# A change to a kernel

A Trainium2 kernel in Tile. Each change is traced through the code before it is run; then its result is given, and at the end why.

## The inputs

From the reference program:

~~~python
kernel_name = 'mk_flamingo_gated_d1_seqx_r4_439fe1'
~~~

The reference program's inputs, by name, type and shape:

~~~text
x: float32 [8, 256, 512]
ctx_2048: float32 [8, 256, 512]
g_xattn: float32 [1]
g_ffn: float32 [1]
L0_xattn_Wq: float32 [1024, 512]
L0_xattn_Wk: float32 [512, 128]
L0_xattn_Wv: float32 [512, 128]
L0_xattn_Wsk: float32 [512, 128]
L0_xattn_Wsv: float32 [512, 128]
L0_xattn_Wo: float32 [512, 512]
L0_ffn_w_router: float32 [512, 128]
L0_ffn_w_gate: float32 [512, 2048]
L0_ffn_w_up: float32 [512, 2048]
L0_ffn_w_down: float32 [256, 512]
L0_ffn_amplitudes: float32 [128, 8, 2]
L0_ffn_expert_scale: float32 [128]
L0_ffn_shared_w_gate: float32 [512, 512]
L0_ffn_shared_w_up: float32 [512, 512]
L0_ffn_shared_w_down: float32 [512, 512]
~~~

## The kernel

This version passes the check below. Parts that the changes do not touch are left out, as marked.

~~~python
from contextlib import ExitStack
from math import prod
import concourse.bass as bass
import concourse.tile as tile
from concourse import mybir
from concourse._compat import with_exitstack
from concourse.masks import make_identity
F32 = mybir.dt.float32
I32 = mybir.dt.int32
AF = mybir.ActivationFunctionType
ALU = mybir.AluOpType
AX = mybir.AxisListType
P = 128
B, T, HID = 8, 256, 512
NT = T // P
NC = HID // P
H, HK, D = 32, 8, 16
G = H // HK
NPAIR = HK // 2
Q = 32
NB = T // Q
NW = 3
WIN = 64
COLS = 2 * NW * Q
NK, I = 8, 256
E, TOPK = 128, 4
SI = 512
NSI = SI // P
LN_EPS, EPS = 1e-5, 1e-8
MASKED = 1e32
# ... lines 31 to 54 left out
):
    nc = tc.nc
    const = ctx.enter_context(tc.tile_pool(name="const", bufs=1))
    one = ctx.enter_context(tc.tile_pool(name="one", bufs=1))
    two = ctx.enter_context(tc.tile_pool(name="two", bufs=2))
    three = ctx.enter_context(tc.tile_pool(name="three", bufs=3))
    four = ctx.enter_context(tc.tile_pool(name="four", bufs=4))
    small = ctx.enter_context(tc.tile_pool(name="small", bufs=4))
    PS = bass.MemoryType.PSUM
    ps_sc = ctx.enter_context(tc.tile_pool(name="ps_sc", bufs=4, space=PS))
    ps_one = ctx.enter_context(tc.tile_pool(name="ps_one", bufs=1, space=PS))
    ps_gu = ctx.enter_context(tc.tile_pool(name="ps_gu", bufs=1, space=PS))
    sums = ctx.enter_context(
        tc.tile_pool(name="sums", bufs=1, space=bass.MemoryType.DRAM)
    )
    turns = [0]
    def next_bank(name):
        turns[0] += 1
        return ps_gu.tile([P, 2, T], F32, tag=f"gu{turns[0] % 3}", name=name)
    def other_bank(n, name):
        return ps_gu.tile([P, 2 * T], F32, tag=f"gu{n}", name=name)
# ... lines 76 to 78 left out
    GAP = 0.007
    def hold():
        me = object()
        queue.append(me)
        while queue[0] is not me or now[0] < given[0] + GAP:
            yield 0.4
    def give():
        queue.pop(0)
        given[0] = now[0]
    loaded = {}
    def load(b):
        xt = three.tile([P, NT, HID], F32, tag="x", name=f"x_{b}")
        nc.sync.dma_start(xt, x[b].rearrange("(t p) d -> p t d", p=P))
        return xt
    def load_context(b):
        ctT = one.tile([P, NC, T], F32, tag="shT" if b == 1 else "ctT", name=f"ctT_{b}")
        nc.sync.dma_start(ctT, context_t[b].rearrange("(c p) t -> p c t", p=P))
        return ctT
    def weight(src, rows, cols, name, eng):
        t = const.tile([P, rows // P, cols], F32, tag=name, name=name)
        eng.dma_start(t, src.rearrange("(c p) n -> p c n", p=P))
        return t
    x_0 = three.tile([P, NT, HID], F32, tag="x", name="x_0")
# ... lines 102 to 106 left out
    wq_sb = const.tile([P, 2 * NC, HID], F32, tag="wq", name="wq")
    for half, eng in enumerate((nc.scalar, nc.sync)):
# ... lines 109 to 117 left out
    ident = const.tile([P, P], F32, tag="ident", name="ident")
    make_identity(nc, ident)
    neghalf = const.tile([P, NT], F32, tag="neghalf", name="neghalf")
    nc.gpsimd.memset(neghalf, -0.5)
    def norm(xt, tiles, name):
        n = len(tiles)
        stats = small.tile([P, NT, 6], F32, tag="stats", name=f"st_{name}")
        mv = small.tile([P, NT, 2], F32, tag="mv", name=f"mv_{name}")
# ... lines 126 to 128 left out
        veps = small.tile([P, NT], F32, tag="veps", name=f"ve_{name}")
        nc.vector.tensor_scalar(veps[:, :n], mv[:, :n, 1], LN_EPS, None, op0=ALU.add)
        rstd = small.tile([P, NT], F32, tag="rstd", name=f"rs_{name}")
        nc.gpsimd.tensor_tensor(rstd[:, :n], veps[:, :n], neghalf[:, :n], ALU.pow)
        def normed():
            xns = []
            for j, t in enumerate(tiles):
                xn = two.tile([P, HID], F32, tag="xn", name=f"xn_{name}_{t}")
                nc.vector.tensor_scalar(
                    xn, xt[:, t, :], mv[:, j, 0:1], rstd[:, j : j + 1],
                    op0=ALU.subtract, op1=ALU.mult,
                )
                xns.append(xn)
            return xns
        return normed
    def transposed(dst, src, t, name, bank):
        pt = bank([P, NC, P], f"tr_{name}_{t}")
        for c in range(NC):
            nc.tensor.transpose(pt[:, c, :], src[:, c * P : (c + 1) * P], ident)
        return lambda: nc.scalar.copy(dst[:, :, t * P : (t + 1) * P], pt)
    first_normed = [norm(loaded[0][0], [t], f"a0_{t}")()[0] for t in range(NT)]
    rows_i = const.tile([P, 1], I32, tag="rows_i", name="rows_i")
    nc.gpsimd.iota(rows_i, pattern=[[0, 1]], base=0, channel_multiplier=1)
    odd_i = const.tile([P, 1], I32, tag="odd_i", name="odd_i")
# ... lines 153 to 155 left out
    kmask = const.tile([P, 2], F32, tag="kmask", name="kmask")
    nc.vector.tensor_copy(kmask[:, 1:2], odd_i)
    nc.vector.tensor_scalar(
        kmask[:, 0:1], kmask[:, 1:2], -1.0, 1.0, op0=ALU.mult, op1=ALU.add
    )
    dist = three.tile([P, NPAIR, COLS], F32, tag="pr", name="dist")[:, 0, : NW * Q]
    slope = const.tile([P, 1], F32, tag="slope", name="slope")
    for g in range(G):
        d = dist[g * Q : (g + 1) * Q, :]
        nc.gpsimd.iota(
            d, pattern=[[-1, NW * Q]], base=WIN, channel_multiplier=1,
            allow_small_or_imprecise_dtypes=True,
        )
        nc.gpsimd.affine_select(
# ... lines 170 to 177 left out
    nbias = const.tile([P, HK, NW * Q], F32, tag="nbias", name="nbias")
    for kv in range(HK):
        nc.gpsimd.tensor_scalar(
            nbias[:, kv], dist, slope, 2.0 ** (-8.0 * G * kv / H), op0=ALU.mult, op1=ALU.mult
        )
    vpad = const.tile([P, NT * 2, (2 * HK + 1) * D], F32, tag="vpad", name="vpad")
    nc.gpsimd.memset(vpad.rearrange("p a n -> p (a n)"), 0.0)
    vbd = const.tile([P, P // Q, NT * 2, HK, 2 * D], F32, tag="vbd", name="vbd")
    gates = const.tile([P, 2], F32, tag="gates", name="gates")
    tg = const.tile([P, 2], F32, tag="tg", name="tg")
    wo_sb = const.tile([P, 2, 2, HID], F32, tag="wo", name="wo")
    mix = const.tile([E, NK], F32, tag="mix", name="mix")
    later = {}
    def other_weights():
        nc.sync.dma_start(gates[:, 0:1], g_xattn.partition_broadcast(P))
        nc.sync.dma_start(gates[:, 1:2], g_ffn.partition_broadcast(P))
        wo_v = wo.rearrange("(c kg r) n -> c r kg n", c=4, kg=4)
        for c in range(4):
            nc.sync.dma_start(
                wo_sb[c * 32 : (c + 1) * 32].rearrange("r kh gp n -> r (kh gp) n"), wo_v[c]
            )
        amp = const.tile([E, NK, 2], F32, tag="amp", name="amp")
        nc.sync.dma_start(amp, amplitudes)
        escale = const.tile([E, 1], F32, tag="escale", name="escale")
        nc.sync.dma_start(escale, expert_scale.rearrange("(e o) -> e o", o=1))
        later["wr"] = weight(w_router, HID, E, "wr", nc.sync)
        return amp, escale
    def first_weights():
        for k in (2, 3, 0, 1):
            for g in range(1, 5):
                load_gu(k, g)
            if k == 2:
                yield 1.0
                later["wd"] = weight(w_down, I, HID, "wd", nc.sync)
                later["sd"] = weight(sw_down[SI // 2 :], SI // 2, HID, "sd", nc.sync)
            if k == 3:
                yield 2.0
                yield from first_sums(2)
                yield 1.0
                yield from first_sums(3)
        yield 3.0
        yield from first_sums(0)
        yield 1.0
        yield from first_sums(1)
    def first_sums(k):
        sub(k, 1, nc.gpsimd)
        yield 1.0
        sub(k, 3, nc.gpsimd)
        keep(k, 1)
        yield 1.0
        sub(k, 2)
        keep(k, 3)
        yield 1.0
        sub(k, 4)
        keep(k, 2)
        yield 1.0
        keep(k, 4)
        summed.add(k)
    def coefficients(amp, escale):
        nc.scalar.activation(tg, gates, AF.Tanh)
        psq = const.tile([E, NK, 2], F32, tag="psq", name="psq")
        nc.gpsimd.tensor_tensor(psq, amp, amp, ALU.mult)
        nc.gpsimd.tensor_tensor(mix, psq[:, :, 0], psq[:, :, 1], ALU.add)
        msum = const.tile([E, 1], F32, tag="msum", name="msum")
        nc.vector.tensor_reduce(msum, mix, AX.X, ALU.add)
        nc.vector.tensor_scalar(msum, msum, EPS, None, op0=ALU.add)
        mrec = const.tile([E, 1], F32, tag="mrec", name="mrec")
        nc.vector.reciprocal(mrec, msum)
        nc.vector.tensor_scalar(mix, mix, mrec, escale, op0=ALU.mult, op1=ALU.mult)
        nc.vector.tensor_scalar(mix, mix, 0.5, None, op0=ALU.mult)
    wgu = {}
    PIECES = NK + 2
    HALF = HID // 2
    scratch = {
        (k, g): sums.tile([P, 2, I], F32, tag=f"s{k}_{g}", name=f"s{k}_{g}")
        for k in range(NK)
        for g in range(1, 5)
    }
    summed = set()
    def load_gu(i, g):
        b, k = divmod(i, PIECES)
        if b >= B or (k >= NK and g > 2):
            return
        wgu[i, g] = ts = [
            two.tile([P, 2, I], F32, tag=f"w{g}{j}", name=f"w{g}{j}_{i}")
            for j in range(1 if g == 3 else 2)
        ]
        if k >= NK:
            for half in range(2):
                nc.sync.dma_start(ts[half], (sw_gate if g == 1 else sw_up)[k - NK, half])
            return
        if g != 3 or k not in summed:
            nc.sync.dma_start(ts[0], (w_gate, w_gate, w_up, w_up)[g - 1][k, int(g in (2, 4))])
        if k in summed:
            nc.sync.dma_start(ts[-1], scratch[k, g])
    def load_down(b, ic):
        wgu[b, "sd", ic] = t = two.tile([P, 2, I], F32, tag="w30", name=f"sd_{b}_{ic}")
        nc.sync.dma_start(t.rearrange("p c n -> p (c n)"), sw_down[ic * P : (ic + 1) * P, :])
    def after(i, g):
        b, k = divmod(i, PIECES)
        if g < 3:
            load_gu(i + 2, g)
        elif k < NK - 2:
            load_gu(i + 2, g)
        elif g == 3:
            load_down(b, k - (NK - 2))
        else:
            load_gu((b + 1) * PIECES + k - NK + 2, g)
    AFTER, BEFORE = 1.8, 0.8
    projected = {}
    ready = set()
    def project_first():
        xt, ctT = loaded[0]
        xnT = two.tile([P, NC, T], F32, tag="xo", name="xnT_0")
        kT = two.tile([P, 2, 2, T], F32, tag="kT", name="kT_0")
        qT = two.tile([P, NB, G, Q], F32, tag="qT", name="qT_0")
        tiles = [slice(t * P, (t + 1) * P) for t in range(NT)]
        def early(name, parts):
            bank = ps_sc.tile([P, 512], F32, tag="sc", name=name)
            return bank.rearrange("p (a n) -> p a n", a=parts)
        def keys(pk, s, cols):
            w_sb, src = ((wsk_sb, ctT), (wk_sb, xnT))[s]
            for c in range(NC):
                nc.tensor.matmul(
                    pk[:, s, cols], lhsT=w_sb[:, c, :], rhs=src[:, c, cols],
                    start=(c == 0), stop=(c == NC - 1),
                )
        def put_keys(pk, s, cols):
            for par in range(2):
                nc.scalar.activation(
                    kT[:, par, s, cols], pk[:, s, cols], AF.Copy, scale=kmask[:, par : par + 1]
                )
        def queries(pq, g, cols, cs):
            for c in cs:
                nc.tensor.matmul(
                    pq, lhsT=wq_sb[:, c, g * P : (g + 1) * P],
                    rhs=(ctT if c < NC else xnT)[:, c % NC, cols],
                    start=(c == 0), stop=(c == 2 * NC - 1),
                )
        def put_queries(pq, g, t):
            blocks = slice(t * NB // NT, (t + 1) * NB // NT)
            nc.scalar.activation(
                qT[:, blocks, g, :], pq.rearrange("p (b q) -> p b q", q=Q), AF.Copy, scale=-0.25
            )
        pk = early("pk_0", 2)
        keys(pk, 0, slice(0, T))
        pqs = [next_bank(f"pq_0_{g}")[:, 0, :P] for g in range(G - 1)]
        pqs.append(ps_one.tile([P, P], F32, tag="one", name="pq_0_3"))
        for g in range(G):
            queries(pqs[g], g, tiles[0], range(NC))
        put_keys(pk, 0, slice(0, T))
        transposed(xnT, first_normed[0], 0, "x0", lambda shape, name: early(name, NC))()
        keys(pk, 1, tiles[0])
# ... lines 331 to 337 left out
        evict = transposed(
            xnT, first_normed[1], 1, "x0",
            lambda shape, name: next_bank(name).rearrange("p t (a n) -> p (t a) n", n=P),
        )
        yield 0.5
        evict()
        pk = next_bank("pk_0_1")
        keys(pk, 1, tiles[1])
        yield 0.6
        put_keys(pk, 1, tiles[1])
        pv = next_bank("pv_0").rearrange("p t (s n) -> p t s n", s=2)
        for t in range(NT):
            for s, (w_sb, src) in enumerate(((wsv_sb, ctT), (wv_sb, xnT))):
# ... lines 351 to 364 left out
    def diagonals(qd, eng):
        for g in range(G):
            at = D * (1 - g % 2)
            eng.dma_start(
                vbd[g * Q : (g + 1) * Q, qd].rearrange("p a k r -> p a (k r)"),
                vpad[qd * Q : (qd + 1) * Q, :, at : at + 2 * HK * D],
            )
    def put_values(pv):
        nc.scalar.copy(
            vpad[:, :, D:].rearrange("p a (k r) -> p a k r", r=2 * D)[:, :, :, :D],
            pv.rearrange("p t s (k d) -> p (t s) k d", d=D),
        )
    def project(b):
        def own():
            yield from hold()
        def bank(shape, name):
            return ps_one.tile(shape, F32, tag="one", name=name)
# ... lines 382 to 392 left out
        xnT = two.tile([P, NC, T], F32, tag="xo", name=f"xnT_{b}")
# ... lines 394 to 400 left out
        kT = two.tile([P, 2, 2, T], F32, tag="kT", name=f"kT_{b}")
        yield from own()
        pk = bank([P, 2, T], f"pk_{b}")
        for s, (w_sb, src) in enumerate(((wsk_sb, ctT), (wk_sb, xnT))):
# ... lines 405 to 417 left out
        qT = two.tile([P, NB, G, Q], F32, tag="qT", name=f"qT_{b}")
# ... lines 419 to 448 left out
    def attention(b):
# ... lines 450 to 452 left out
        oT = two.tile([P, 2, 2, T], F32, tag="xo", name=f"oT_{b}")
# ... lines 454 to 459 left out
        def seen(row, qb):
            return row.rearrange("p (s k) -> p s k", s=2)[:, :, max(0, NW - 1 - qb) * Q :]
        taken = [0]
        def bank(name):
            taken[0] += 1
            if b == 0 and taken[0] > 4 * NPAIR and taken[0] % 6 < 2:
                return other_bank(taken[0] % 6, name)
            return ps_sc.tile([P, 2 * COLS + P], F32, tag="sc", name=name)
# ... lines 468 to 497 left out
        def exponentials():
            for part, nmax, den in exps:
                nc.scalar.activation(
                    part, part, AF.Exp, bias=nmax, scale=-1.0, accum_out=den
                )
            exps.clear()
        exps = []
        def divide(i, j, pr, den):
            rden = small.tile([P, NPAIR], F32, tag="rden", name=f"rd_{b}_{i}_{j}")
            nc.vector.reciprocal(rden, den)
            for p in range(NPAIR):
                part = seen(pr[:, p, :], groups[i][1] + j)
                nc.gpsimd.tensor_scalar(
                    part, part, rden[:, p : p + 1], 1.0, op0=ALU.mult, op1=ALU.mult
                )
        def turn(u, pr, pt):
            qb = groups[u // 2][1] + u % 2
            lo = max(0, NW - 1 - qb) * Q
            nc.vector.transpose(
                pt[:, u % 4].rearrange("p c (s k) -> p (c s) k", s=2)[:, :, lo:],
                pr.rearrange("p c (s k) -> p (c s) k", s=2)[:, :, lo:],
            )
        def values(m, s, pt, scs):
            par, qb0 = groups[2 * m]
            kbs = range(max(0, qb0 - NW + 1), qb0 + P // Q)
            for kb in kbs:
                lo, hi = max(kb, qb0) - qb0, min(kb + NW - qb0, P // Q)
                for c in range(NPAIR):
                    for gp in range(2):
# ... lines 527 to 532 left out
                        )
                        nc.tensor.matmul(
                            scs[gp][
                                32 * c : 32 * (c + 1), 2 * COLS + lo * Q : 2 * COLS + hi * Q
# ... lines 537 to 540 left out
                            rhs=moving,
                            start=(kb == kbs[0] and s == 0),
                            stop=(kb == kbs[-1] and s == 1),
                            skip_group_check=True,
                        )
        def take(m, scs):
            par, qb0 = groups[2 * m]
            for gp in range(2):
                nc.scalar.copy(
                    oT[:, gp, par, qb0 * Q : qb0 * Q + P], scs[gp][:, 2 * COLS :]
                )
        n = len(groups)
        prs, dens, pts = {}, {}, {}
        for u in range(2 * n + 4):
            i, j = divmod(u, 2)
            m = i // 2 - 1 if i >= 3 and i % 2 else None
            if j == 0:
                if i < n:
                    scs = score(i)
                elif m is not None:
                    scs = [bank(f"sc_{b}_{i}_{p}") for p in range(2)]
            if m is not None:
                values(m, j, pts[m], scs)
            exponentials()
            if i < n:
                prs[u] = three.tile([P, NPAIR, COLS], F32, tag="pr", name=f"pr_{b}_{u}")
                nmax = small.tile([P, NPAIR], F32, tag="nmax", name=f"nm_{b}_{u}")
                dens[u] = small.tile([P, NPAIR], F32, tag="den", name=f"dn_{b}_{u}")
            yield 1.0
            for step, ps in enumerate(((2,), (3,), (0, 1))):
                if b > 0 and u in (1, 2) and step < 2:
                    diagonals(2 * (u - 1) + step, nc.sync)
                exponentials()
                for p in ps:
                    if i < n:
                        soften(i, j, p, scs, prs[u], nmax, dens[u])
                if step == (0 if b > 0 else 1) and 0 <= u - 1 < 2 * n:
                    divide((u - 1) // 2, (u - 1) % 2, prs[u - 1], dens.pop(u - 1))
                if step == (1 if b > 0 else 2) and 0 <= u - 2 < 2 * n:
                    k = (u - 2) // 4
                    if (u - 2) % 4 == 0:
                        pts[k] = two.tile(
                            [P, P // Q, NPAIR, COLS], F32, tag="pt", name=f"pt_{b}_{k}"
                        )
                    turn(u - 2, prs.pop(u - 2), pts[k])
                if step == 1 and j == 1 and m is not None:
                    take(m, scs)
                    if m == n // 4 - 1:
                        start(tail(b, 0, oT), 0.30 if b > 0 else 0.22, total=37.0)
                if u < 2 * n + 2:
                    yield 1.0 if i < n else 0.8
        start(tail(b, 1, oT), 0.31 if b > 0 else 0.16, total=37.0)
        yield 0.1
    hTs, coef, turned = {}, {}, set()
    sides = {}
    def token_sums(b, hT):
        sT = one.tile([P, NC, T], F32, tag="sT", name=f"sT_{b}").rearrange(
            "p s (c n) -> p s c n", n=P
        )
        a11, a12 = hT[:, : NC // 2, :P], hT[:, NC // 2 :, :P]
        a21, a22 = hT[:, : NC // 2, P:], hT[:, NC // 2 :, P:]
        nc.vector.tensor_add(sT[:, 0], a21, a22)
        nc.vector.tensor_sub(sT[:, 1], sT[:, 0], a11)
        nc.vector.tensor_sub(sT[:, 2], a11, a21)
        nc.vector.tensor_sub(sT[:, 3], a12, sT[:, 1])
        return sT
    def tail(b, t, oT):
        mine = []
        def take_bank():
            mine.append(b > 0 or "fed" in ready)
            if mine[-1]:
                yield from hold()
        def give_bank():
            if mine[-1]:
                give()
        def bank(shape, name):
            if mine[-1]:
                return ps_one.tile(shape, F32, tag="one", name=name)
            flat = other_bank(2 - 2 * t, name)[:, : prod(shape[1:])]
            return flat.rearrange("p (a n) -> p a n", a=shape[1]) if len(shape) == 3 else flat
        n = f"{b}_{t}"
        xt, _ = loaded[b]
        yield 2.0
        while t > 0 and (b, t - 1) not in turned:
            yield 0.4
        yield from take_bank()
        po = bank([P, HID], f"po_{n}")
        for ch in range(4):
            nc.tensor.matmul(
                po, lhsT=oT[:, ch // 2, ch % 2, t * P : (t + 1) * P],
                rhs=wo_sb[:, ch % 2, ch // 2, :], start=(ch == 0), stop=(ch == 3),
            )
        yield 4.5
        nc.vector.scalar_tensor_tensor(
            out=xt[:, t, :], in0=po, scalar=tg[:, 0:1], in1=xt[:, t, :],
            op0=ALU.mult, op1=ALU.add,
        )
        give_bank()
# ... lines 639 to 642 left out
        if t == 0:
            hTs[b] = two.tile([P, NC, T], F32, tag="hT", name=f"hT_{b}")
        hT = hTs[b]
        yield from take_bank()
        evict = transposed(hT, xn, t, f"f{b}", bank)
        yield 2.5
        evict()
        give_bank()
        yield 2.5
        turned.add((b, t))
        if t == NT - 1:
            sides[b] = token_sums(b, hT)
        yield from take_bank()
        pl = bank([P, E], f"pl_{n}")
        for c in range(NC):
            nc.tensor.matmul(
                pl, lhsT=hT[:, c, t * P : (t + 1) * P], rhs=later["wr"][:, c, :],
                start=(c == 0), stop=(c == NC - 1),
            )
        yield 3.5
        nmax = small.tile([P, 1], F32, tag="rnm", name=f"rnm_{n}")
        nc.vector.tensor_reduce(nmax, pl, AX.X, ALU.max, negate=True)
        prob = one.tile([P, E + 4], F32, tag="prob", name=f"prob_{n}")
        nc.gpsimd.memset(prob[:, E:], -1.0)
        den = small.tile([P, 1], F32, tag="rdn", name=f"rdn_{n}")
# ... lines 668 to 670 left out
        rden = small.tile([P, 1], F32, tag="rrd", name=f"rrd_{n}")
        nc.vector.reciprocal(rden, den)
        nc.vector.tensor_scalar(prob[:, :E], prob[:, :E], rden, None, op0=ALU.mult)
        top = small.tile([P, 8], F32, tag="top", name=f"top_{n}")
        nc.vector.max(out=top, in_=prob[:, :E])
        tsum = small.tile([P, 1], F32, tag="tsum", name=f"tsum_{n}")
        nc.vector.tensor_reduce(tsum, top[:, :TOPK], AX.X, ALU.add)
        nc.vector.memset(top[:, TOPK:], -1.0)
        rest = one.tile([P, E + 4], F32, tag="rest", name=f"rest_{n}")
        nc.vector.match_replace(out=rest, in_to_replace=top, in_values=prob, imm_value=0.0)
        sel = rest[:, :E]
        nc.vector.tensor_sub(sel, prob[:, :E], sel)
        nc.vector.tensor_scalar(tsum, tsum, EPS, None, op0=ALU.add)
        rts = small.tile([P, 1], F32, tag="rts", name=f"rts_{n}")
        nc.vector.reciprocal(rts, tsum)
        yield 4.0
        yield from take_bank()
        pst = bank([P, P], f"pst_{n}")
        nc.tensor.transpose(pst, sel, ident)
        yield 2.5
        selT = one.tile([P, P], F32, tag="selT", name=f"selT_{n}")
        nc.scalar.copy(selT, pst)
        give_bank()
        yield 1.5
        yield from take_bank()
        pc = bank([P, NK], f"pc_{n}")
        nc.tensor.matmul(pc, lhsT=selT, rhs=mix, start=True, stop=True)
        yield 2.5
        cf = small.tile([P, NK], F32, tag="cf", name=f"cf_{n}")
        nc.vector.tensor_scalar(cf, pc, rts, None, op0=ALU.mult)
        give_bank()
        coef[b, t] = cf
        yield 0.0
    def sub(k, which, eng=None):
        (b11, t1), (b21, t2), (b12,), (b22, t4) = (wgu[k, g] for g in range(1, 5))
        out, one, other = {
            1: (t1, b12, b11), 2: (t2, b22, t1), 3: (b12, b22, b12), 4: (t4, b21, t2)
        }[which]
        (eng or (nc.vector if which in (1, 3) else nc.gpsimd)).tensor_sub(out, one, other)
    def keep(k, *groups):
        for g in groups:
            nc.sync.dma_start(scratch[k, g], wgu[k, g][-1])
    stored = set()
    def tanh(gate, name):
        th = four.tile([P, I], F32, tag="th", name=name)
        nc.scalar.activation(th, gate, AF.Tanh, scale=0.5)
        return th
    def silu2(th, gate):
        nc.vector.scalar_tensor_tensor(
            out=th, in0=th, scalar=1.0, in1=gate, op0=ALU.add, op1=ALU.mult
        )
    def feed_forward(b):
        while b > 0 and b - 1 not in stored:
            yield 0.2
        while b not in sides:
            yield 0.2
        ready.add("fed")
        hT = hTs[b]
        xt, _ = loaded[b]
        mixed = [one.tile([P, I], F32, tag=f"mixed{t}", name=f"mixed_{b}_{t}") for t in range(NT)]
        ths = {}
        sT = sides.pop(b)
        lower, upper = range(NC // 2), range(NC // 2, NC)
        sides_of = {
            1: [hT[:, c, :P] for c in lower],
            2: [hT[:, c, :P] for c in upper],
            3: [sT[:, 3, c, :] for c in lower],
            4: [hT[:, c, P:] for c in upper],
            5: [sT[:, 0, c, :] for c in lower],
            6: [sT[:, 1, c, :] for c in lower],
            7: [sT[:, 2, c, :] for c in lower],
        }
        weights_of = {1: (1, 0), 5: (1, 1), 2: (2, 0), 6: (2, 1), 7: (3, 0), 3: (4, 0), 4: (4, 1)}
        def block(k, m, dst, first=False):
            g, j = weights_of[m]
            w = wgu[b * PIECES + k, g][j]
            for c in range(NC // 2):
                nc.tensor.matmul(
                    dst, lhsT=sides_of[m][c], rhs=w[:, c, :],
                    start=(first and c == 0), stop=(c == NC // 2 - 1), skip_group_check=True,
                )
        odd, even, tiles = {}, {}, {}
        def tmp(pool, tag, k):
            t = tiles[tag, k] = pool.tile([P, I], F32, tag=tag, name=f"{tag}_{b}_{k}")
            return t
        def one_and_five(k):
            odd[k] = next_bank(f"m15_{b}_{k}")
            block(k, 1, odd[k][:, 0, :], first=True)
            block(k, 5, odd[k][:, 1, :])
            after(b * PIECES + k, 1)
        def keep_one_and_five(k):
            nc.scalar.copy(tmp(two, "u", k), odd[k][:, 0, :])
            nc.scalar.copy(tmp(two, "m5", k), odd[k][:, 1, :])
        def seven_and_six(k):
            even[k] = next_bank(f"m76_{b}_{k}")
            block(k, 7, even[k][:, 0, :], first=True)
            block(k, 6, even[k][:, 1, :])
            after(b * PIECES + k, 3)
        def keep_seven(k):
            u, m7 = tiles["u", k], tmp(two, "m7", k)
            nc.scalar.copy(m7, even[k][:, 0, :])
            yield 0.6
            nc.vector.tensor_add(u, u, even[k][:, 1, :])
            nc.gpsimd.tensor_add(m7, m7, u)
            nc.gpsimd.tensor_add(m7, m7, tiles.pop(("m5", k)))
        def two_and_three(k):
            block(k, 2, odd[k][:, 0, :])
            block(k, 3, odd[k][:, 1, :])
            after(b * PIECES + k, 2)
        def first_tile(k):
            bank = odd.pop(k)
            nc.vector.tensor_add(tmp(one, "up0", k), tiles["u", k], bank[:, 1, :])
            th = tanh(bank[:, 0, :], f"th_{b}_0_{k}")
            yield 0.6
            silu2(th, bank[:, 0, :])
            ths[k, 0] = th
        def four(k):
            block(k, 4, even[k][:, 0, :])
            after(b * PIECES + k, 4)
        def second_gate(k):
            gate = tmp(one, "gate1", k)
            nc.vector.tensor_add(gate, tiles.pop(("u", k)), even.pop(k)[:, 0, :])
            yield 0.5
            th = tanh(gate, f"th_{b}_1_{k}")
            yield 0.6
            silu2(th, gate)
            ths[k, 1] = th
        def mix_product(k, t):
            th, up = ths.pop((k, t)), tiles.pop(("m7" if t else "up0", k))
            nc.vector.scalar_tensor_tensor(
                out=th if k else mixed[t], in0=th, scalar=coef[b, t][:, k : k + 1], in1=up,
                op0=ALU.mult, op1=ALU.mult,
            )
            if k:
                nc.gpsimd.tensor_add(mixed[t], mixed[t], th)
        for k in range(NK):
            late = b == 0 and k > 3
            more = b == 0 and 3 < k + 1 < NK
            one_and_five(k)
            if late:
                keep(k, 3)
            if k:
                yield from first_tile(k - 1)
            yield 1.13 if k else 1.73
            if k:
                four(k - 1)
            keep_one_and_five(k)
            if k:
                mix_product(k - 1, 0)
                yield 0.86
            if late:
                keep(k, 2)
            seven_and_six(k)
            if k:
                yield from second_gate(k - 1)
            if more:
                sub(k + 1, 1)
            yield 0.63 if k else 1.73
            if late:
                keep(k, 4)
                summed.add(k)
            two_and_three(k)
            if k:
                mix_product(k - 1, 1)
            yield from keep_seven(k)
            if more:
                sub(k + 1, 3)
                sub(k + 1, 2)
                sub(k + 1, 4)
            yield 1.13
            if more:
                keep(k + 1, 1)
        i = b * PIECES + NK
        shT = one.tile([P, NSI, T], F32, tag="shT", name=f"shT_{b}")
        def act(ic, pg):
            th = tanh(pg[:, 0, :], f"sth_{b}_{ic}")
            yield 0.7
            silu2(th, pg[:, 0, :])
            nc.vector.scalar_tensor_tensor(
                out=shT[:, ic, :], in0=th, scalar=0.5, in1=pg[:, 1, :],
                op0=ALU.mult, op1=ALU.mult,
            )
        last = None
        for ic in range(NSI):
            pg = next_bank(f"ps_{b}_{ic}")
            for j in range(2):
                w = wgu[i + ic // 2, j + 1]
                for c in range(NC):
                    nc.tensor.matmul(
                        pg[:, j, :], lhsT=w[c // 2][:, c % 2, ic % 2 * P : (ic % 2 + 1) * P],
                        rhs=hT[:, c, :], start=(c == 0), stop=(c == NC - 1),
                    )
                if ic == 0:
                    if j == 0:
                        yield from first_tile(NK - 1)
                        yield 1.13
                        four(NK - 1)
                        mix_product(NK - 1, 0)
                        yield 0.86
                    else:
                        yield from second_gate(NK - 1)
                        yield 0.63
            if ic % 2:
                for g in range(1, 3):
                    after(i + ic // 2, g)
            cost = 3.46 if ic > 0 else 0.0
            if last is not None:
                yield from act(*last)
                cost -= 0.7
            last = ic, pg
            if ic == 1:
                mix_product(NK - 1, 1)
            yield cost
            if ic == 2:
                pm = next_bank(f"pm_{b}").rearrange("p t (j n) -> p t j n", j=2)
                for t in range(NT):
                    for j in range(2):
                        nc.tensor.transpose(
                            pm[:, t, j, :], mixed[t][:, j * P : (j + 1) * P], ident
                        )
        mT = one.tile([P, NT, 2, P], F32, tag="mT", name=f"mT_{b}")
        nc.scalar.copy(mT, pm)
        late = act(*last)
        down = [wgu[b, "sd", ic].rearrange("p c n -> p (c n)") for ic in range(NSI // 2)]
        down += [later["sd"][:, ic, :] for ic in range(NSI // 2)]
        pds = []
        for t in range(NT):
            po = next_bank(f"pd_{b}_{t}").rearrange("p a n -> p (a n)")
            pds.append(po)
            for ic in range(NSI // 2):
                nc.tensor.matmul(
                    po, lhsT=shT[:, ic, t * P : (t + 1) * P], rhs=down[ic],
                    start=(ic == 0), stop=False,
                )
        for k in range(2):
            load_gu((b + 1) * PIECES + k, 3)
        cost = 3.46
        for step in late:
            yield step
            cost -= step
        yield cost
        for t, po in enumerate(pds):
            inner = [(mT[:, t, j, :], later["wd"][:, j, :]) for j in range(2)]
            inner += [
                (shT[:, ic, t * P : (t + 1) * P], down[ic]) for ic in range(NSI // 2, NSI)
            ]
            for j, (lhsT, rhs) in enumerate(inner):
                nc.tensor.matmul(po, lhsT=lhsT, rhs=rhs, start=False, stop=(j == len(inner) - 1))
            yield 3.46
            nc.vector.scalar_tensor_tensor(
                out=xt[:, t, :], in0=po, scalar=tg[:, 1:2], in1=xt[:, t, :],
                op0=ALU.mult, op1=ALU.add,
            )
            nc.sync.dma_start(out[b, t * P : (t + 1) * P, :], xt[:, t, :])
        stored.add(b)
    EARLY, FIRST = -0.2, -0.04
    active = []
    def start(gen, length, at=None, total=8.0):
        active.append([now[0] if at is None else at, gen, length / total])
    def once(what, *args):
        what(*args)
        yield 0.0
    def run(until):
        while active:
            item = min(active, key=lambda a: a[0])
            if item[0] >= until:
                return
            now[0] = item[0]
            cost = next(item[1], None)
            if cost is None:
                active.remove(item)
            else:
                item[0] += cost * item[2]
    with tc.manual_schedule():
        first = project_first()
        next(first)
        coef_in = other_weights()
        start(attention(0), 0.42, at=-0.62, total=74.1)
        start(first, 0.12, at=-0.615, total=7.1)
        start(project(1), 0.54, at=-0.54, total=44.0)
        start(first_weights(), 0.42, at=-0.52, total=25.0)
        start(once(coefficients, *coef_in), 1.0, at=-0.46)
        at = -0.2
        while 0 not in sides:
            at += 0.005
            run(at)
        for b in range(B):
            if b > 0:
                run(b + EARLY)
                if b + 1 < B:
                    start(attention(b + 1), 0.86, at=b + EARLY, total=74.1)
                run(float(b))
                at = float(b)
            else:
                start(attention(1), 0.74, at=max(at, FIRST), total=74.1)
            start(feed_forward(b), b + 1.0 - at, at=at, total=73.2)
            if b + 2 < B:
                start(project(b + 2), 0.62, at=b + (0.01 if b > 0 else -0.06), total=60.0)
        run(float(B + 1))
_INS = [
    "x", "ctx_2048", "g_xattn", "g_ffn",
    "L0_xattn_Wq", "L0_xattn_Wk", "L0_xattn_Wv", "L0_xattn_Wsk", "L0_xattn_Wsv", "L0_xattn_Wo",
# ... lines 973 to 976 left out
def kernel(**inputs):
    import numpy as np
    import concourse.bacc as bacc
    from concourse.bass_utils import run_bass_kernel_spmd
    nc = bacc.Bacc("TRN2", target_bir_lowering=False, num_devices=1)
    arrays, args = {}, []
    for name in _INS:
# ... lines 984 to 986 left out
        if name == "ctx_2048":
            a = a.transpose(0, 2, 1)
        if name.endswith(("w_gate", "w_up")):
            a = a.reshape(2, 2, P, -1, I).transpose(3, 0, 2, 1, 4)
        a = np.ascontiguousarray(a)
        arrays[f"in_{name}"] = a
        args.append(
            nc.dram_tensor(f"in_{name}", a.shape, mybir.dt.from_np(a.dtype), kind="ExternalInput").ap()
        )
    args.append(nc.dram_tensor("out_0", (B, T, HID), F32, kind="ExternalOutput").ap())
    with tile.TileContext(nc) as tc:
        gated_block(tc, *args)
    r = run_bass_kernel_spmd(nc, [arrays], core_ids=[0])
    return r.results[0]["out_0"]
~~~

## The check

Each version is built for the chip and then run in the instruction-level simulator with its race detector on. The run must end, and the outputs must be finite and agree with the reference within bounds. A version can fail by a data race, a semaphore race, a deadlock, NaN or inf, wrong values, a read of memory that it has not written, or a refusal by the build. The simulator fills memory that was never written with NaN and refuses most reads of bytes that still belong to an earlier tile. Tile gives a tile its slot at its first write; tiles of one tag take their slots in the order in which the code first writes them, while other ready work may be reordered; a deadlock over slots is found when the kernel is built. The race detector takes semaphore waits and drains, with what follows from them, as order. Queue order serves between TensorE's matmuls and transposes, except in the row-tile case below; on another engine it does not order a compute instruction's write after an earlier compute instruction's read, whatever the distance. It also counts as data races, when nothing orders them, two engines on one PSUM bank and 32-partition quadrant, reads included; two matmuls from different row tiles of one tiling mode into one bank and quadrant; and two Pool instructions in which different Q7 cores both read or both write the same 16 partitions, the cores being counted from each operand's start partition. A wait on an engine's compute instruction covers its earlier compute instructions. Most reads of SBUF or PSUM bytes last written under another tensor's name are refused, padding included.

## Change 1, to the kernel above

~~~diff
--- before.py
+++ after.py
@@ -209,7 +209,10 @@
             if k == 2:
                 yield 1.0
                 later["wd"] = weight(w_down, I, HID, "wd", nc.sync)
-                later["sd"] = weight(sw_down[SI // 2 :], SI // 2, HID, "sd", nc.sync)
+                later["sd"] = sd = const.tile([P, NSI // 2, HID], F32, tag="sd", name="sd")
+                nc.sync.dma_start(
+                    sd, sw_down.rearrange("(j o p) n -> o p j n", o=2, p=P)[1]
+                )
             if k == 3:
                 yield 2.0
                 yield from first_sums(2)
@@ -250,24 +253,22 @@
     HALF = HID // 2
     scratch = {
         (k, g): sums.tile([P, 2, I], F32, tag=f"s{k}_{g}", name=f"s{k}_{g}")
-        for k in range(NK)
+        for k in range(PIECES)
         for g in range(1, 5)
     }
     summed = set()
     def load_gu(i, g):
         b, k = divmod(i, PIECES)
-        if b >= B or (k >= NK and g > 2):
+        if b >= B:
             return
         wgu[i, g] = ts = [
             two.tile([P, 2, I], F32, tag=f"w{g}{j}", name=f"w{g}{j}_{i}")
             for j in range(1 if g == 3 else 2)
         ]
-        if k >= NK:
-            for half in range(2):
-                nc.sync.dma_start(ts[half], (sw_gate if g == 1 else sw_up)[k - NK, half])
-            return
         if g != 3 or k not in summed:
-            nc.sync.dma_start(ts[0], (w_gate, w_gate, w_up, w_up)[g - 1][k, int(g in (2, 4))])
+            of_bases, of_shared = ((w_gate, sw_gate), (w_up, sw_up))[(g - 1) // 2]
+            src = of_bases[k] if k < NK else of_shared[k - NK]
+            nc.sync.dma_start(ts[0], src[int(g in (2, 4))])
         if k in summed:
             nc.sync.dma_start(ts[-1], scratch[k, g])
     def load_down(b, ic):
@@ -275,14 +276,10 @@
         nc.sync.dma_start(t.rearrange("p c n -> p (c n)"), sw_down[ic * P : (ic + 1) * P, :])
     def after(i, g):
         b, k = divmod(i, PIECES)
-        if g < 3:
+        if g == 3 and k >= NK:
+            load_down(b, 2 * (k - NK))
+        else:
             load_gu(i + 2, g)
-        elif k < NK - 2:
-            load_gu(i + 2, g)
-        elif g == 3:
-            load_down(b, k - (NK - 2))
-        else:
-            load_gu((b + 1) * PIECES + k - NK + 2, g)
     AFTER, BEFORE = 1.8, 0.8
     projected = {}
     ready = set()
@@ -593,7 +590,11 @@
         yield 0.1
     hTs, coef, turned = {}, {}, set()
     sides = {}
-    def token_sums(b, hT):
+    def token_sums(b):
+        if (b, NT - 1) in turned and (b == 0 or b - 1 in unsided):
+            sides[b] = sums_of_tokens(b, hTs[b])
+    unsided = set()
+    def sums_of_tokens(b, hT):
         sT = one.tile([P, NC, T], F32, tag="sT", name=f"sT_{b}").rearrange(
             "p s (c n) -> p s c n", n=P
         )
@@ -650,8 +651,7 @@
         give_bank()
         yield 2.5
         turned.add((b, t))
-        if t == NT - 1:
-            sides[b] = token_sums(b, hT)
+        token_sums(b)
         yield from take_bank()
         pl = bank([P, E], f"pl_{n}")
         for c in range(NC):
@@ -744,11 +744,21 @@
         def block(k, m, dst, first=False):
             g, j = weights_of[m]
             w = wgu[b * PIECES + k, g][j]
-            for c in range(NC // 2):
-                nc.tensor.matmul(
-                    dst, lhsT=sides_of[m][c], rhs=w[:, c, :],
-                    start=(first and c == 0), stop=(c == NC // 2 - 1), skip_group_check=True,
-                )
+            if k < NK:
+                for c in range(NC // 2):
+                    nc.tensor.matmul(
+                        dst, lhsT=sides_of[m][c], rhs=w[:, c, :],
+                        start=(first and c == 0), stop=(c == NC // 2 - 1), skip_group_check=True,
+                    )
+                return
+            for ic in range(2):
+                cols = slice(ic * P, (ic + 1) * P)
+                for c in range(NC // 2):
+                    nc.tensor.matmul(
+                        dst[:, cols], lhsT=w[:, c, cols], rhs=sides_of[m][c],
+                        start=(first and ic == c == 0), stop=(c == NC // 2 - 1),
+                        skip_group_check=True,
+                    )
         odd, even, tiles = {}, {}, {}
         def tmp(pool, tag, k):
             t = tiles[tag, k] = pool.tile([P, I], F32, tag=tag, name=f"{tag}_{b}_{k}")
@@ -797,15 +807,24 @@
             ths[k, 1] = th
         def mix_product(k, t):
             th, up = ths.pop((k, t)), tiles.pop(("m7" if t else "up0", k))
+            if k >= NK:
+                nc.vector.scalar_tensor_tensor(
+                    out=shT[:, 2 * (k - NK) : 2 * (k - NK) + 2, t * P : (t + 1) * P],
+                    in0=th.rearrange("p (c n) -> p c n", n=P), scalar=0.5,
+                    in1=up.rearrange("p (c n) -> p c n", n=P), op0=ALU.mult, op1=ALU.mult,
+                )
+                return
             nc.vector.scalar_tensor_tensor(
                 out=th if k else mixed[t], in0=th, scalar=coef[b, t][:, k : k + 1], in1=up,
                 op0=ALU.mult, op1=ALU.mult,
             )
             if k:
                 nc.gpsimd.tensor_add(mixed[t], mixed[t], th)
-        for k in range(NK):
+        for k in range(PIECES):
             late = b == 0 and k > 3
-            more = b == 0 and 3 < k + 1 < NK
+            more = b == 0 and 3 < k + 1 < PIECES
+            if k == NK:
+                shT = one.tile([P, NSI, T], F32, tag="shT", name=f"shT_{b}")
             one_and_five(k)
             if late:
                 keep(k, 3)
@@ -840,88 +859,62 @@
             yield 1.13
             if more:
                 keep(k + 1, 1)
-        i = b * PIECES + NK
-        shT = one.tile([P, NSI, T], F32, tag="shT", name=f"shT_{b}")
-        def act(ic, pg):
-            th = tanh(pg[:, 0, :], f"sth_{b}_{ic}")
-            yield 0.7
-            silu2(th, pg[:, 0, :])
-            nc.vector.scalar_tensor_tensor(
-                out=shT[:, ic, :], in0=th, scalar=0.5, in1=pg[:, 1, :],
-                op0=ALU.mult, op1=ALU.mult,
-            )
-        last = None
-        for ic in range(NSI):
-            pg = next_bank(f"ps_{b}_{ic}")
-            for j in range(2):
-                w = wgu[i + ic // 2, j + 1]
-                for c in range(NC):
-                    nc.tensor.matmul(
-                        pg[:, j, :], lhsT=w[c // 2][:, c % 2, ic % 2 * P : (ic % 2 + 1) * P],
-                        rhs=hT[:, c, :], start=(c == 0), stop=(c == NC - 1),
-                    )
-                if ic == 0:
-                    if j == 0:
-                        yield from first_tile(NK - 1)
-                        yield 1.13
-                        four(NK - 1)
-                        mix_product(NK - 1, 0)
-                        yield 0.86
-                    else:
-                        yield from second_gate(NK - 1)
-                        yield 0.63
-            if ic % 2:
-                for g in range(1, 3):
-                    after(i + ic // 2, g)
-            cost = 3.46 if ic > 0 else 0.0
-            if last is not None:
-                yield from act(*last)
-                cost -= 0.7
-            last = ic, pg
-            if ic == 1:
-                mix_product(NK - 1, 1)
-            yield cost
-            if ic == 2:
-                pm = next_bank(f"pm_{b}").rearrange("p t (j n) -> p t j n", j=2)
-                for t in range(NT):
-                    for j in range(2):
-                        nc.tensor.transpose(
-                            pm[:, t, j, :], mixed[t][:, j * P : (j + 1) * P], ident
-                        )
-        mT = one.tile([P, NT, 2, P], F32, tag="mT", name=f"mT_{b}")
-        nc.scalar.copy(mT, pm)
-        late = act(*last)
-        down = [wgu[b, "sd", ic].rearrange("p c n -> p (c n)") for ic in range(NSI // 2)]
-        down += [later["sd"][:, ic, :] for ic in range(NSI // 2)]
-        pds = []
-        for t in range(NT):
-            po = next_bank(f"pd_{b}_{t}").rearrange("p a n -> p (a n)")
-            pds.append(po)
-            for ic in range(NSI // 2):
-                nc.tensor.matmul(
-                    po, lhsT=shT[:, ic, t * P : (t + 1) * P], rhs=down[ic],
-                    start=(ic == 0), stop=False,
-                )
-        for k in range(2):
-            load_gu((b + 1) * PIECES + k, 3)
-        cost = 3.46
-        for step in late:
-            yield step
-            cost -= step
-        yield cost
-        for t, po in enumerate(pds):
-            inner = [(mT[:, t, j, :], later["wd"][:, j, :]) for j in range(2)]
-            inner += [
-                (shT[:, ic, t * P : (t + 1) * P], down[ic]) for ic in range(NSI // 2, NSI)
-            ]
-            for j, (lhsT, rhs) in enumerate(inner):
-                nc.tensor.matmul(po, lhsT=lhsT, rhs=rhs, start=False, stop=(j == len(inner) - 1))
-            yield 3.46
+        down = [
+            wgu[b, "sd", ic].rearrange("p c n -> p (c n)") if ic % 2 == 0
+            else later["sd"][:, ic // 2, :]
+            for ic in range(NSI)
+        ]
+        last = PIECES - 1
+        def shared(po, t, ic, **flags):
+            nc.tensor.matmul(po, lhsT=shT[:, ic, t * P : (t + 1) * P], rhs=down[ic], **flags)
+        def mixture(po, t, j):
+            nc.tensor.matmul(
+                po, lhsT=mT[:, t, j, :], rhs=later["wd"][:, j, :], start=False, stop=False
+            )
+        def put(po, t):
             nc.vector.scalar_tensor_tensor(
                 out=xt[:, t, :], in0=po, scalar=tg[:, 1:2], in1=xt[:, t, :],
                 op0=ALU.mult, op1=ALU.add,
             )
             nc.sync.dma_start(out[b, t * P : (t + 1) * P, :], xt[:, t, :])
+        unsided.add(b)
+        token_sums(b + 1)
+        po0 = next_bank(f"pd_{b}_0").rearrange("p a n -> p (a n)")
+        for ic in range(2):
+            shared(po0, 0, ic, start=(ic == 0), stop=False)
+        yield from first_tile(last)
+        yield 1.13
+        four(last)
+        mix_product(last, 0)
+        yield 0.86
+        pm = next_bank(f"pm_{b}").rearrange("p t (j n) -> p t j n", j=2)
+        for t in range(NT):
+            for j in range(2):
+                nc.tensor.transpose(pm[:, t, j, :], mixed[t][:, j * P : (j + 1) * P], ident)
+        yield from second_gate(last)
+        mT = one.tile([P, NT, 2, P], F32, tag="mT", name=f"mT_{b}")
+        nc.scalar.copy(mT, pm)
+        shared(po0, 0, 3, start=False, stop=False)
+        yield 0.86
+        mix_product(last, 1)
+        for j in range(2):
+            mixture(po0, 0, j)
+        yield 1.73
+        shared(po0, 0, 2, start=False, stop=True)
+        po1 = next_bank(f"pd_{b}_1").rearrange("p a n -> p (a n)")
+        shared(po1, 1, 0, start=True, stop=False)
+        load_gu((b + 1) * PIECES, 3)
+        shared(po1, 1, 1, start=False, stop=False)
+        yield 2.6
+        put(po0, 0)
+        for j in range(2):
+            mixture(po1, 1, j)
+        yield 1.73
+        shared(po1, 1, 2, start=False, stop=False)
+        load_gu((b + 1) * PIECES + 1, 3)
+        shared(po1, 1, 3, start=False, stop=True)
+        yield 2.5
+        put(po1, 1)
         stored.add(b)
     EARLY, FIRST = -0.2, -0.04
     active = []
@@ -963,7 +956,7 @@
                 at = float(b)
             else:
                 start(attention(1), 0.74, at=max(at, FIRST), total=74.1)
-            start(feed_forward(b), b + 1.0 - at, at=at, total=73.2)
+            start(feed_forward(b), b + 1.0 - at, at=at, total=72.9)
             if b + 2 < B:
                 start(project(b + 2), 0.62, at=b + (0.01 if b > 0 else -0.06), total=60.0)
         run(float(B + 1))
~~~

### Trace

1. Hunks in order.
   - `later["sd"]`: same tag and shape [128, 2, 512], now every second 128-row group of `sw_down`.
   - `scratch`: DRAM tiles for k = 0..9.
   - `load_gu`: shared pieces 8 and 9 take the g = 1..4 layout, tags `w10`..`w41`.
   - `after`: `load_down` for g = 3, k ≥ 8, otherwise `load_gu(i + 2, g)`.
   - `token_sums`: gated by `turned` and `unsided`, tag `sT`.
   - `block`: transposed products for k ≥ 8.
   - `mix_product`: writes `shT` for k ≥ 8.
   - Main loop: 10 pieces.
   - Ending: rewritten around po0, pm, po1 and tag `w30`.
   - `total` becomes 72.9.

2. Row mapping. `"(j o p) n -> o p j n"` with o=2, index 1, gives rows 128..255 (j=0) and 384..511 (j=1). `down` takes `later["sd"][:, ic // 2, :]` for ic = 1 and 3, which matches. Even ic reads `wgu[b, "sd", ic]`. `load_down(b, 2 * (k - NK))` fills keys 0 and 2 from rows 0.. and 256.., so all four chunks agree.

3. Loads of pieces 8 and 9. The host reshape gives `sw_gate` the form [piece, half, P, 2, I], so `src[int(g in (2, 4))]` is [128, 2, 256] and fits a tile. For b=0, `after(6, g)` loads piece 8 and `after(7, g)` piece 9. Who writes `ts[1]` of piece 8, not yet in `summed`? `more` holds at k=7 (3 < 8 < 10), so `sub(8, 1)`, `sub(8, 3)`, `sub(8, 2)`, `sub(8, 4)` run before `one_and_five(8)`. At k=8 the same happens for 9; at k=9 `more` is false. Every t1, t2, t4 has a writer.

4. Scratch for 8 and 9. `keep(8, 1)` ends trip 7. `keep(8, 3)`, `keep(8, 2)` and `keep(8, 4)` come in trip 8, each before the `after` that replaces its tile, since `after(8, 4)` sits in `four(8)` in trip 9. Piece 9 is alike. The first reload is `after(16, g)` in b=1, well after `summed.add(8)`.

5. Does first-write order in tag `w11` (two slots) close a cycle? Tile 8 is first written in trip 7, tile 10 by `after(8, 1)` in trip 8, and tile 9 only later in trip 8 by `sub(9, 1)`, so 10 precedes 9.
   - Tile 10 needs tile 7's slot. Its readers are block 5 of 7, `keep(7, 1)` and `sub(7, 2)`, all written earlier.
   - Tile 9 then needs tile 8's slot. Readers `sub(8, 2)`, `keep(8, 1)` and block 5 of 8 are earlier too.
   - Tile 11, from `after(9, 1)`, needs a slot while 10 is live until b=1. Tile 9's readers (`sub(9, 2)`, `keep(9, 1)`, block 5 of 9) all precede it. Slots come from a free pool rather than a strict ring, so 11 takes tile 9's.

6. Tag `w21`: tile 10 is written in `two_and_three(8)`, before `sub(9, 2)`. Tile 7's slot is free, and tile 8's t2 has been read by block 6, `keep(8, 2)` and `sub(8, 4)`. Tile 11 takes tile 9's slot after block 6 of 9. Tag `w41`: tile 9 is written in trip 8 after `four(7)`, and tile 10 in trip 9 after `four(8)`. Both are clear.

7. Tag `w30`: order 8, 9, sd0, sd2, next 0, next 1. sd0 is written after block 7 of 8, sd2 after block 7 of 9. Next 0 comes after `shared(po1, 1, 0)`, the last read of sd0. Next 1 comes after `shared(po1, 1, 2)`, the last read of sd2. At b=7 `load_gu` returns on `b >= B`.

8. `block` at k=8: `lhsT=w[:, c, cols]` is [128, 128] and the moving side [128, 128], so `dst[:, cols]` holds intermediate index on partitions and tokens on columns. Start is set only at ic=c=0 of blocks 1 and 7. The Trainium skill's PSUM page says `first_mm` clears the bits of the whole 2 KiB bank and that a later matmul without it overwrites where the bit is clear. Chunk ic=1 and the other half therefore overwrite, and blocks 2, 3 and 4 add. The sums are elementwise and survive the transposition: gate0 = M1+M2, up0 = M1+M6+M5+M3, gate1 = M1+M6+M7+M4, up1 = M7+M1+M6+M5.

9. `mix_product` at k=8 writes `shT[:, 0:2, t*128:...]` from `th` viewed [128, 2, 128]; k=9 writes 2:4. The 0.5 undoes `silu2`'s doubling. `shT` is assigned at k=8, before `mix_product(8, 0)` in trip 9. Tag `shT` also held ctT_1. The printed start of `project(1)` at -0.54 with length 0.54 puts its reads long before trip 9 of b=0; its unseen lines are not guessed at.

10. PSUM rotation over three tags. Let odd9 be n and even9 n+1.
    - po0 is n+2, tag of even8, last read by `second_gate(8)` in trip 9.
    - pm is n+3, tag of odd9, finished by `first_tile(last)`.
    - po1 is n+4, tag of even9, finished by `second_gate(last)`.
    - The next batch's odd0, even0, odd1 reuse po0, pm, po1 after `put`, the mT copy and `put`.

    Tile orders same-bank accesses through its tracker.

11. Accumulation. po0: 0 (start), 1, 3, mixtures, 2 (stop). po1: 0 (start), 1, mixtures, 2, 3 (stop). Chunks 2 and 3 at t=0 need `mix_product(last, 0)`, which precedes `shared(po0, 0, 3)`. At t=1 they need `mix_product(last, 1)`, also earlier. mT is assigned before the first `mixture`. Both `mixed` tiles are complete after trip 8, before the pm transposes.

12. `token_sums`: is `sT` replaced too soon, or made twice? `unsided.add(b)` follows blocks 3, 5, 6, 7 of piece 9, the last readers. Whichever of turned (b+1, 1) and `unsided` comes second creates it, exactly once. `token_sums(8)` stops on `turned`.

13. Timing of `coef`. New yields: 5.19 + 9 × 6.05 + 13.11 = 72.75, under 72.9, so the pace is nearly the old one. From turned to `coef[0, 1]` the tail(0, 1) needs 16.5 × 0.16/37 ≈ 0.07, while `mix_product(0, 1)` comes about 9 units, 0.12, into `feed_forward(0)`. For b ≥ 1 the tail starts near b-0.34 with length 0.31. Holds may delay it, but the first use lies near b+0.1.

14. Temporaries: up0_9 is written after `mix_product(8, 0)`, gate1_9 after tanh and `silu2` of 8, m7_9 with two slots. SBUF tags keep their sizes.

15. No fault found. The riskiest new access is the out-of-order first write in tag `w11` (10, then 9, then 11). It is closed by block 5 of piece 9 standing before `after(b * PIECES + k, 1)` in `one_and_five`. The forecast is a pass, with remaining doubt on slot choice and on unseen lines.

Verdict before the run: it passes the check (chance of passing: 85 in 100).

### Result

The version passed the check. It also gave the right result on a Trainium2 chip.

## Why change 1 passed

A near version deadlocked:

~~~text
DeadlockException: Deadlock detected!
Tile sT_7_11929 (needed by I-11930, InstTensorTensor from kernel.py::599) is waiting for a slot of tag 'sT' of pool 'one' (bufs=1); all of that tag's slots are held by sT_6_10560.
Tile m15_6_9_11994 (needed by I-11995, InstMatmult from kernel.py::754) is waiting for a slot of tag 'gu2' of pool 'ps_gu' (bufs=1); all of that tag's slots are held by m76_6_7_11863.
Tile w10_71_12003 (needed by I-12005, InstDMACopy from kernel.py::271) is waiting for a slot of tag 'w10' of pool 'two' (bufs=2); all of that tag's slots are held by w10_69_11833, w10_70_11907.
[cut]
~~~

From that version to this one:

~~~diff
--- before.py
+++ after.py
@@ -591,5 +591,9 @@
     hTs, coef, turned = {}, {}, set()
     sides = {}
-    def token_sums(b, hT):
+    def token_sums(b):
+        if (b, NT - 1) in turned and (b == 0 or b - 1 in unsided):
+            sides[b] = sums_of_tokens(b, hTs[b])
+    unsided = set()
+    def sums_of_tokens(b, hT):
         sT = one.tile([P, NC, T], F32, tag="sT", name=f"sT_{b}").rearrange(
             "p s (c n) -> p s c n", n=P
@@ -648,6 +652,5 @@
         yield 2.5
         turned.add((b, t))
-        if t == NT - 1:
-            sides[b] = token_sums(b, hT)
+        token_sums(b)
         yield from take_bank()
         pl = bank([P, E], f"pl_{n}")
@@ -875,4 +878,6 @@
             )
             nc.sync.dma_start(out[b, t * P : (t + 1) * P, :], xt[:, t, :])
+        unsided.add(b)
+        token_sums(b + 1)
         po0 = next_bank(f"pd_{b}_0").rearrange("p a n -> p (a n)")
         for ic in range(2):
@@ -952,5 +957,5 @@
             else:
                 start(attention(1), 0.74, at=max(at, FIRST), total=74.1)
-            start(feed_forward(b), b + 1.0 - at, at=at, total=71.7)
+            start(feed_forward(b), b + 1.0 - at, at=at, total=72.9)
             if b + 2 < B:
                 start(project(b + 2), 0.62, at=b + (0.01 if b > 0 else -0.06), total=60.0)
~~~

The tightest place is `sT`, a tag of pool `one` with one slot. The change makes pieces 8 and 9 of a batch read it too: blocks 3, 5, 6 and 7 take `sides_of` views of `sT`. In the kernel before the change its last reader, block 3 of piece 7, was issued at about 45.8 of some 73 yield units, and piece 7 ended at about 47.5. Now piece 9 ends at 59.64 of 72.75, about 0.82 of the batch, while the next batch's second tail can reach `turned.add((b, t))` near 0.79 by the yields and lengths. The pacing that kept the two apart before no longer does.

The guard `b - 1 in unsided` holds the sums back, and `unsided.add(b)` stands after the piece loop. `token_sums(b + 1)` then makes them if the tail came first. The diff also changes `total` from 71.7, which is under the sum of 72.75 and so let each batch run late into the next, to 72.9; in a batch that begins on time that moves the end of piece 9 only from about 0.83 to 0.82 of the batch, still later than 0.79.

The near version wrote them at once when `t == NT - 1`. Its message shows `sT_7` waiting for the slot held by `sT_6`, while `m15_6_9`, the bank of piece 9 that must be filled to finish with `sT_6`, waits for `gu2`, held by `m76_6_7`. That bank is freed by the Vector add in `second_gate(7)`, likely queued behind the `sT_7` add. The slot rule comes from the statement of Tile under "The check" and the message; the queue link is likely, since the message is cut.

The trace in hindsight. Step 12 decided it: it asks whether `sT` is replaced too soon and closes that with `unsided.add(b)` after piece 9. Step 15 ranks tag `w11` as the riskiest access, but the near run broke at `sT`; step 5's account of `w11` recounts correctly.

Step 13 is false for one batch: "For b ≥ 1 the tail starts near b-0.34". For b = 1 the printed start is at least -0.04 with length 0.74, so nominally b-0.30 or later; the conclusion stands. Its sum of 72.75 is right; its "about 9 units" before `mix_product(0, 1)` counts to 9.51, which only widens the margin.

Step 9 and the tail timing in step 13 rest partly on left-out lines. The pass settles the doubts on slot choice and unseen lines for the build and simulator; the separate chip run gave the right result.

To carry over. When a change makes more loop trips read a tile of a one-slot tag, check that the next batch's first write of that tag is issued after the new last reader, rather than kept apart by schedule timing.
